# A change to a kernel

A Trainium2 kernel in Tile. Each change is traced through the code before it is run; then its result is given, and at the end why.

## The kernel

This version passes the check below. Parts that the changes do not touch are left out, as marked.

~~~python
from contextlib import ExitStack
import concourse.bass as bass
import concourse.tile as tile
from concourse import mybir
from concourse.bass import ts
from concourse.masks import make_identity
from concourse._compat import with_exitstack
F32 = mybir.dt.float32
I32 = mybir.dt.int32
AF = mybir.ActivationFunctionType
ALU = mybir.AluOpType
AX = mybir.AxisListType
P = 128
B = 32
EPS = 1e-5
WSCALE = 1.0 / 127.0
# ... lines 17 to 39 left out
):
    nc = tc.nc
    N, T, C = x.shape
    HID = w_gate.shape[0]
    NT = T // P
    NF = C // P
# ... lines 46 to 55 stand in the diff
    half = const.tile([P, NS * NT], F32)
# ... lines 57 to 70 stand in the diff
        return t
# ... lines 72 to 89 stand in the diff
            self.gen, self.rate, self.owed = gen, weight / cols, 0.0
            self.over = False
            sides.append(self)
        def run(self, cols):
            self.owed += cols * self.rate
            while self.owed > 0.0 and not self.over:
                w = next(self.gen, self)
                self.over = w is self
                self.owed -= 1.0 if w is None or self.over else w
        def finish(self):
            for _ in self.gen:
                pass
            self.over = True
            if self in sides:
                sides.remove(self)
    def spend(cols):
        for side in sides:
            side.run(cols)
# ... lines 108 to 115 left out
    GC = 3 * C + 1
# ... lines 117 to 119 left out
    lT = const.tile([P, NF, C], F32, name="lT")
    rv = const.tile([P, NF, C], F32, name="rv")
    wl = const.tile([P, C], F32, name="wl")
    obrow = const.tile([P, C], F32, name="obrow")
    sel = const.tile([1, P], F32, name="sel")
# ... lines 125 to 136 stand in the diff
            self.dng = by_feature(dn_g, "dng", nc.sync)
            self.glast = const.tile([P, 1], F32, name="glast")
            nc.sync.dma_start(self.glast, dn_g[C - 1 : C].partition_broadcast(P))
            self.put = wk.tile([P, NF, P], F32, tag="rhs", name="put", bufs=4)
            nc.gpsimd.memset(self.put, 0.0)
            nc.gpsimd.tensor_copy(self.put[:, :, LAST:P], self.dnb.unsqueeze(2))
        def load(self, lo_, hi_):
# ... lines 144 to 159 left out
        def fold(self, lo_, hi_):
            cut = slice(lo_, hi_)
            pb = ps_f.tile([P, 512], F32, tag="mm", name=f"pbias_{lo_}")
            pb = pb[:, : hi_ - lo_]
            for f in range(NF):
                nc.tensor.matmul(
                    pb, lhsT=self.put[:, f, :], rhs=self.gw[f][:, cut],
# ... lines 167 to 178 left out
            nc.vector.tensor_tensor(
                self.wt[NF - 1][:, cut], self.wt[NF - 1][:, cut], pb, ALU.add
            )
        def keys(self):
            self.fold(*CUTS[0])
# ... lines 184 to 190 stand in the diff
                    nc.tensor.transpose(
                        pt[:, ts(f, P)], self.wt[f][:, lo_ + o * P : lo_ + (o + 1) * P], ident
                    )
                nc.scalar.copy(dst[:, o, :], pt[:, :C])
            return dst
        def product(self, dst, leftT, right, name):
            pp = ps_f.tile([P, NF, C], F32, tag="mm", name=f"p{name}")
# ... lines 198 to 204 left out
        def rest(self):
# ... lines 206 to 208 left out
            kT_ = self.turned(C, "wkT")
# ... lines 210 to 216 left out
            pl = ps_f.tile([P, C], F32, tag="mm", name="pwl")
            for f in range(NF):
# ... lines 219 to 221 left out
                nc.tensor.matmul(
                    pl[:, ts(f, P)], lhsT=ones, rhs=spread_[:, f, :], start=True, stop=True
                )
            nc.scalar.copy(wl, pl)
# ... lines 226 to 255 stand in the diff
        for c in range(NT):
            nc.vector.bn_stats(st[:, c, :], src[:, c, :])
            nc.vector.bn_aggr(mv[:, c, :], st[:, c, :])
            yield
        return mv
    def rsqrt(dst, src):
        nc.gpsimd.tensor_tensor(dst, src, neghalf[:, : src.shape[1]], ALU.pow)
    class Norm:
        def __init__(self, src, tag):
            self.src, self.tag = src, tag
            self.st = small.tile(
                [P, NT, nc.vector.BN_STATS_DIM], F32, tag="bnst", name=f"bnst_{tag}"
            )
            self.mv = small.tile(
                [P, NT, nc.vector.BN_AGGR_DIM], F32, tag="bnmv", name=f"bnmv_{tag}"
            )
        def measure(self, c):
            for i in (c, c + 1):
                nc.vector.bn_stats(self.st[:, i, :], self.src[:, i, :])
            for i in (c, c + 1):
                nc.vector.bn_aggr(self.mv[:, i, :], self.st[:, i, :])
            if c + 2 == NT:
                ve = small.tile([P, NT], F32, tag="ve", name=f"ve_{self.tag}")
# ... lines 279 to 292 stand in the diff
        return m.rearrange("p (c g i) -> p g c i", g=NB, c=NT)
    def to_features(src, dst, tag):
        for f in range(NF):
            pt = ps_f.tile([P, 512], F32, tag="mm", name=f"tp_{tag}_{f}")
            for c in range(NT):
                nc.tensor.transpose(pt[:, ts(c, P)], src[:, c, ts(f, P)], ident)
            nc.scalar.copy(grouped(dst[:, f, :]), natural(pt))
        spend(T)
    class Turn:
# ... lines 302 to 309 stand in the diff
            )
            for g in range(NB):
                nc.sync.dma_start(
                    self.way[:, :, g, :].rearrange("q i t -> i q t"),
                    self.blocks[g * B : (g + 1) * B].rearrange("i q c t -> i q (c t)"),
                )
        def fetch(self, dst):
            nc.sync.dma_start(dst, self.way.rearrange("(f q) i g t -> (q i) f (g t)", f=NF))
    def spread(m):
        return m.unsqueeze(1).to_broadcast([P, NT, P])
# ... lines 320 to 329 stand in the diff
            out=vv[:, 1, :], in0=vv[:, 0, :], scalar=EPS, in1=mv[:, :, 1],
            op0=ALU.mult, op1=ALU.add,
        )
        rr = small.tile([P, 2, NT], F32, tag="rr", name=f"rr_{n}")
        rsqrt(rr.rearrange("p a t -> p (a t)"), vv.rearrange("p a t -> p (a t)"))
# ... lines 335 to 345 stand in the diff
        nc.vector.tensor_scalar(left, left, 1.0 / C, None, ALU.mult)
        both = small.tile([P, NT], F32, tag="both", name=f"both_{n}")
        nc.vector.tensor_tensor(both, rr[:, 0, :], rr[:, 1, :], ALU.mult)
        s.r2 = small.tile([P, 2, NT], F32, tag="r2", name=f"r2_{n}", bufs=5)
# ... lines 350 to 353 left out
        for c in range(NT):
            nc.vector.tensor_scalar(
                s.a[:, c, :], s.a[:, c, :], left[:, c : c + 1], rr[:, 0, c : c + 1],
                ALU.subtract, ALU.mult,
            )
# ... lines 359 to 369 stand in the diff
                yield
            t.fetch(s.ag)
        yield
    def rates(s):
        n = s.n
        s.lr = small.tile([P, NT], F32, tag="lr", name=f"lr_{n}", bufs=5)
        for c in range(NT):
            junk = wk.tile([P, C], F32, tag="junk", name=f"jl_{n}_{c}", bufs=1)
            nc.vector.tensor_tensor_reduce(
                out=junk, in0=s.a[:, c, :], in1=wl, scale=1.0, scalar=0.0,
                op0=ALU.mult, op1=ALU.add, accum_out=s.lr[:, c : c + 1],
            )
            yield
        nc.vector.tensor_tensor(s.lr, s.lr, s.r2[:, 0, :], ALU.mult)
        yield
    def to_keys(s):
        to_features(s.a, s.ag, f"a{s.n}")
# ... lines 387 to 394 stand in the diff
                pk, lhsT=wa[:, f, ts(o, P)], rhs=s.ag[:, f, :],
                start=(f == 0), stop=(f == NF - 1),
            )
        nc.scalar.copy(natural(s.kT[:, o, :]), grouped(pk))
        nc.scalar.copy(natural(s.aT[:, o, :]), grouped(s.ag[:, o, :]))
        spend(NF * 512)
    def gram(s, j):
        n = s.n
        if j == 0:
            s.gd = wk.tile([P, NT, P], F32, tag="gd", name=f"gd_{n}", bufs=2)
            s.go = {}
        w = (NT - j) * P
        pg = ps_a.tile([P, 512], F32, tag="mm", name=f"pg_{n}_{j}")
        for f in range(NF):
            nc.tensor.matmul(
                pg[:, :w], lhsT=s.kT[:, f, ts(j, P)], rhs=s.kT[:, f, j * P :],
                start=(f == 0), stop=(f == NF - 1),
            )
# ... lines 413 to 421 stand in the diff
        s.gs = s.gs.rearrange("p b a r -> p b (a r)")
# ... lines 423 to 429 stand in the diff
        for slot, s in enumerate(seqs):
            for j in range(NT):
                junk = wk.tile([P, C], F32, tag="junk", name=f"js_{s.n}_{j}", bufs=1)
                nc.vector.tensor_tensor_reduce(
                    out=junk[:, :P], in0=s.gd[:, j, :], in1=ident, scale=1.0, scalar=0.0,
# ... lines 435 to 441 left out
        yield
        for slot, s in enumerate(seqs):
            s.kn = kn[:, slot, :]
            nc.vector.tensor_tensor(s.kn, s.kn, s.r2[:, 0, :], ALU.mult)
# ... lines 446 to 459 stand in the diff
        nc.vector.tensor_scalar(ndi, di, -1.0, None, ALU.mult)
        nc.vector.tensor_tensor(
# ... lines 462 to 499 stand in the diff
        nc.vector.transpose(x[quarter[1], :, 2, :], s.yb[quarter[1]])
        s.rhs = wk.tile([P, C], F32, tag="rhs", name=f"rhs_{n}_0", bufs=4)
        nc.vector.tensor_scalar(s.rhs, s.a[:, 0, :], s.kn[:, 0:1], None, ALU.mult)
        yield
        pw = ps_a.tile([P, NT, 2, B], F32, tag="mm", name=f"pw_{n}_32")
# ... lines 505 to 513 left out
        py = ps_a.tile([P, NT, B], F32, tag="mm", name=f"py_{n}_32")
# ... lines 515 to 523 left out
        pw = ps_a.tile([P, NT, 2, B], F32, tag="mm", name=f"pw_{n}_64")
# ... lines 525 to 536 left out
        py = ps_a.tile([P, NT, 2 * B], F32, tag="mm", name=f"py_{n}_64")
# ... lines 538 to 540 left out
                start=True, stop=True,
            )
        nc.vector.tensor_copy(y[upper, :, lower], py[upper])
        yield
# ... lines 545 to 551 stand in the diff
            if i == 0:
                rhs = s.rhs
            else:
                rhs = wk.tile([P, C], F32, tag="rhs", name=f"rhs_{n}_{i}", bufs=4)
                pr = ps_a.tile([P, C], F32, tag="mm", name=f"pr_{n}_{i}")
# ... lines 557 to 561 left out
                nc.vector.scalar_tensor_tensor(
                    out=rhs, in0=s.a[:, i, :], scalar=s.kn[:, i : i + 1], in1=pr,
                    op0=ALU.mult, op1=ALU.subtract,
                )
                yield
            pu = ps_a.tile([P, C], F32, tag="mm", name=f"pu_{n}_{i}")
# ... lines 568 to 574 stand in the diff
        for o in range(NF):
            for c in range(nk):
                nc.tensor.matmul(
                    s.pp[:, o, :], lhsT=lhs[:, c, ts(o, P)], rhs=rhs[:, c, :],
# ... lines 579 to 582 left out
    def gather(s):
        yield from contract(s, s.dp, s.a, NT, "f")
        s.fT = wk.tile([P, NF, C], F32, tag="fz", name=f"fT_{s.n}", bufs=4)
        nc.scalar.copy(s.fT, s.pp)
        nc.gpsimd.tensor_copy(s.a[:, :, C - 1 : C], s.hlast)
    def through_values(s):
        yield from contract(s, s.fT, rv, NF, "z")
        s.z = wk.tile([P, NF, C], F32, tag="fz", name=f"z_{s.n}", bufs=4)
        nc.scalar.copy(s.z, s.pp)
    def through_keys(s):
        yield from contract(s, lT, s.z, NF, "m")
        s.m = wk.tile([P, NF, C], F32, tag="fz", name=f"m_{s.n}", bufs=4)
        nc.scalar.copy(s.m[:, : NF - 1, :], s.pp[:, : NF - 1, :])
        nc.vector.tensor_tensor(s.m[:, NF - 1, :], s.pp[:, NF - 1, :], obrow, ALU.add)
    class Project:
        def __init__(self, ps, acc, srcT, w, nk, tag, factor=None):
            self.ps, self.acc, self.srcT, self.w, self.nk, self.tag = ps, acc, srcT, w, nk, tag
            self.factor = factor
        def step(self, c):
            if self.factor is not None or c % 2 == 0:
                self.po = self.ps.tile([P, 2, C], F32, tag="mm", name=f"po_{self.tag}_{c}")
            for f in range(self.nk):
                src = self.srcT[f] if isinstance(self.srcT, list) else self.srcT[:, f, :]
# ... lines 606 to 618 left out
            spend(self.nk * C)
    def answer(s):
        pr = Project(ps_a, s.a, s.aT, s.m, NF, f"d{s.n}", s.r2[:, 0, :])
        s.norm = Norm(s.a, f"m{s.n}")
        for c in range(NT):
# ... lines 624 to 652 stand in the diff
                pa, lhsT=w1s[:, f, ts(o, P)], rhs=s.hT[:, f, :],
                start=(f == 0), stop=(f == NF - 1),
            )
        for c in range(0, NT, NT // 2):
            some = slice(c, c + NT // 2)
            nc.scalar.activation(
                natural(s.act[:, o, :])[:, :, some], grouped(pa)[:, :, some], AF.Relu,
                bias=b1s[:, o : o + 1], scale=1.0,
            )
        spend(NF * 512)
    def mlp_out(s, half_):
        if half_ == 0:
            s.project = Project(ps_f, s.acc, s.act, w2s, NF, f"m{s.n}")
            s.norm = Norm(s.acc, f"f{s.n}")
# ... lines 667 to 708 stand in the diff
        gens = [normalized(s) for s in seqs]
        while gens:
            for gen in list(gens):
# ... lines 712 to 720 stand in the diff
            for gen in list(gens):
                if next(gen, gens) is gens:
                    gens.remove(gen)
# ... lines 724 to 795 stand in the diff
        next(rest)
        whole(through_values(one))
        whole(rest)
        if following:
            prep.finish()
        whole(through_keys(one))
        whole(through_values(two))
# ... lines 803 to 810 stand in the diff
            keys(following[1], 0)
# ... lines 812 to 829 stand in the diff
        b2s = const.tile([P, C], F32, name="b2s")
        nc.scalar.dma_start(b2s, b2.partition_broadcast(P))
        for _ in normalized(first[0]):
            pass
        to_keys(first[0])
        gates.keys()
        for _ in normalized(first[1]):
            pass
        given = new_given(0)
# ... lines 839 to 906 stand in the diff
def kernel(**inputs):
    import numpy as _np
    import concourse.bacc as _bacc
# ... lines 910 to 914 left out
    for name in _INS:
        a = _np.ascontiguousarray(inputs[name])
        arrays[f"in_{name}_dram"] = a
        args.append(nc.dram_tensor(f"in_{name}_dram", a.shape, _mybir.dt.from_np(a.dtype), kind="ExternalInput").ap())
    for i, (shape, dtype) in enumerate(_OUTS):
        dt = _mybir.dt.from_np(_np.dtype(dtype))
        args.append(nc.dram_tensor(f"out_{i}_dram", shape, dt, kind="ExternalOutput").ap())
# ... lines 922 to 926 left out
~~~

## The check

Each version is built for the chip and then run in the instruction-level simulator with its race detector on. The run must end, and the outputs must be finite and agree with the reference within bounds. A version can fail by a data race, a semaphore race, a deadlock, NaN or inf, wrong values, a read of memory that it has not written, or a refusal by the build. The simulator fills memory that was never written with NaN and refuses most reads of bytes that still belong to an earlier tile. Tile gives a tile its slot at its first write; tiles of one tag take their slots in the order in which the code first writes them, while other ready work may be reordered; a deadlock over slots is found when the kernel is built. The race detector takes semaphore waits and drains, with what follows from them, as order. Queue order serves between TensorE's matmuls and transposes, except in the row-tile case below; on another engine it does not order a compute instruction's write after an earlier compute instruction's read, whatever the distance. It also counts as data races, when nothing orders them, two engines on one PSUM bank and 32-partition quadrant, reads included; two matmuls from different row tiles of one tiling mode into one bank and quadrant; and two Pool instructions in which different Q7 cores both read or both write the same 16 partitions, the cores being counted from each operand's start partition. A wait on an engine's compute instruction covers its earlier compute instructions. Most reads of SBUF or PSUM bytes last written under another tensor's name are refused, padding included.

## Change 1, to the kernel above

~~~diff
--- before.py
+++ after.py
@@ -46,10 +46,10 @@
     NH = HID // P
     NB = P // B
     NS = 2
-    NQ = P // (NS * NB * NT)
-    CQ = B // NQ
-    PREPARE = 20 * 1024
+    PLAIN = 12
+    PREPARE = 12 * 1024
     INVERT = 22 * 1024
+    INVERT_FIRST = 14 * 1024
     const = ctx.enter_context(tc.tile_pool(name="const", bufs=1))
     ident = const.tile([P, P], F32)
     make_identity(nc, ident)
@@ -57,14 +57,6 @@
     nc.gpsimd.memset(half, 0.5)
     neghalf = const.tile([P, 2 * NT], F32)
     nc.gpsimd.memset(neghalf, -0.5)
-    own = const.tile([P, CQ, B], F32)
-    nc.gpsimd.memset(own, 0.0)
-    for q in range(NQ):
-        mine = own[q * (P // NQ) : (q + 1) * (P // NQ), :, :]
-        nc.gpsimd.affine_select(
-            out=mine, in_=mine, pattern=[[-1, CQ], [1, B]],
-            compare_op=ALU.not_equal, fill=1.0, base=-q * CQ, channel_multiplier=0,
-        )
     def zeros(shape, name):
         t = const.tile(shape, F32, name=name)
         nc.gpsimd.memset(t, 0.0)
@@ -72,18 +64,36 @@
     xparts = [zeros([P, NT, 3, B], f"xparts{i}") for i in range(NS)]
     wparts = [zeros([P, NT, 2, B], f"wparts{i}") for i in range(NS)]
     yfull = [zeros([P, NT, P], f"yfull{i}") for i in range(NS)]
-    xpool = ctx.enter_context(tc.tile_pool(name="xpool", bufs=2))
     wk = ctx.enter_context(tc.tile_pool(name="wk", bufs=2))
     small = ctx.enter_context(tc.tile_pool(name="small", bufs=4))
     dram = ctx.enter_context(tc.tile_pool(name="dram", bufs=2, space=bass.MemoryType.DRAM))
     ps_a = ctx.enter_context(tc.tile_pool(name="ps_a", bufs=4, space=bass.MemoryType.PSUM))
     ps_f = ctx.enter_context(tc.tile_pool(name="ps_f", bufs=4, space=bass.MemoryType.PSUM))
-    def load_x(n, why="first"):
-        xt = xpool.tile(
-            [P, NT, C], F32, tag=why, name=f"x_{why}_{n}", bufs=2 if why == "first" else 3
-        )
-        nc.sync.dma_start(xt, x[n].rearrange("(c p) d -> p c d", p=P))
-        return xt
+    class Columns:
+        def __init__(self, n):
+            self.nq = P // (n * NT * NB)
+            self.nc = B // self.nq
+            self.unit = const.tile([P, self.nc, B], F32, name=f"unit{n}")
+            first = small.tile([B, self.nc, B], F32, tag="unit", name=f"first{n}", bufs=2)
+            nc.gpsimd.memset(first, 0.0)
+            nc.gpsimd.affine_select(
+                out=first, in_=first, pattern=[[-1, self.nc], [1, B]],
+                compare_op=ALU.not_equal, fill=1.0, base=0, channel_multiplier=-self.nc,
+            )
+            row = dram.tile([self.nq, self.nc, B], F32, name=f"row{n}")
+            nc.gpsimd.dma_start(row, first[: self.nq])
+            nc.gpsimd.dma_start(
+                self.unit, row.unsqueeze(0).to_broadcast([P // self.nq, self.nq, self.nc, B])
+            )
+    columns = Columns(NS)
+    def load_x(n, dst):
+        nc.sync.dma_start(dst, x[n].rearrange("(c p) d -> p c d", p=P))
+    def big(name):
+        return wk.tile([P, NT, C], F32, tag="a", name=name, bufs=8)
+    def load_a(s):
+        if s.a is None:
+            s.a = big(f"a_{s.n}")
+        load_x(s.n, s.a)
     sides = []
     class Side:
         def __init__(self, gen, weight, cols):
@@ -125,12 +135,10 @@
     nc.gpsimd.memset(sel, 0.0)
     nc.gpsimd.memset(sel[:, LAST:P], 1.0)
     class Gates:
-        def __init__(self):
-            self.gw = [
-                wk.tile([P, GC], F32, tag="a", name=f"gw{f}", bufs=4) for f in range(NF)
-            ]
-            self.gb = wk.tile([1, GC], F32, tag="act", name="gb")
-            self.wlast = wk.tile([P, GC], F32, tag="act", name="wlast")
+        def __init__(self, gw):
+            self.gw = gw
+            self.gb = wk.tile([1, GC], F32, tag="feat", name="gb", bufs=4)
+            self.wlast = wk.tile([P, GC], F32, tag="feat", name="wlast", bufs=4)
             self.wt = [wk.tile([P, GC], F32, tag="dp", name=f"wt{f}") for f in range(NF)]
             self.load(*CUTS[0])
             self.dnb = by_feature(dn_b, "dnb", nc.sync)
@@ -184,7 +192,7 @@
             for f in range(NF):
                 nc.scalar.copy(wa[:, f, :], self.wt[f][:, C : 2 * C])
         def turned(self, lo_, name):
-            dst = wk.tile([P, NF, C], F32, tag="hid", name=name, bufs=NH + 1)
+            dst = wk.tile([P, NF, C], F32, tag="hid", name=name, bufs=NS * NH)
             for o in range(NF):
                 pt = ps_f.tile([P, 512], F32, tag="mm", name=f"p{name}_{o}")
                 for f in range(NF):
@@ -226,30 +234,38 @@
         def load_rest(self):
             self.load(*CUTS[1])
             self.load(*CUTS[2])
-            self.ow = wk.tile([P, NF, C], F32, tag="hid", name="ow", bufs=NH + 1)
+            self.ow = wk.tile([P, NF, C], F32, tag="hid", name="ow", bufs=NS * NH)
             nc.scalar.dma_start(self.ow, out_w.rearrange("(c p) o -> p c o", p=P))
             self.obs = wk.tile([P, C], F32, tag="rhs", name="obs", bufs=4)
             nc.scalar.dma_start(self.obs, out_b.partition_broadcast(P))
     wgT = const.tile([P, NF, HID], F32, name="wgT")
     wuT = const.tile([P, NF, HID], F32, name="wuT")
     wdT = const.tile([P, NH, C], F32, name="wdT")
-    def dequant(src, dst, name):
-        rows, cols = src.shape
-        nr, ncl = rows // P, cols // P
-        k = 1024 // cols
-        for r0 in range(0, nr, k):
-            m = min(k, nr - r0)
-            wi = wk.tile([P, m, cols], I32, tag="h", name=f"{name}_i{r0}")
-            nc.sync.dma_start(
-                wi, src[r0 * P : (r0 + m) * P].rearrange("(r p) c -> p r c", p=P)
-            )
-            wf = wk.tile([P, m, cols], F32, tag="hT", name=f"{name}_f{r0}", bufs=3)
-            nc.scalar.mul(wf, wi, WSCALE)
-            for cc in range(ncl):
-                pt = ps_f.tile([P, 512], F32, tag="mm", name=f"{name}_t{cc}_{r0}")
-                for r in range(m):
-                    nc.tensor.transpose(pt[:, ts(r, P)], wf[:, r, ts(cc, P)], ident)
-                nc.scalar.copy(dst[:, cc, r0 * P : (r0 + m) * P], pt[:, : m * P])
+    class Dequant:
+        def __init__(self, src, name, tag, bufs):
+            rows, self.cols = src.shape
+            self.name, self.parts = name, []
+            k = 1024 // self.cols
+            for r0 in range(0, rows // P, k):
+                m = min(k, rows // P - r0)
+                wi = wk.tile([P, m, self.cols], I32, tag=tag, name=f"{name}_i{r0}", bufs=bufs)
+                self.parts.append((r0, m, wi))
+            self.src = src
+        def load(self):
+            for r0, m, wi in self.parts:
+                nc.sync.dma_start(
+                    wi, self.src[r0 * P : (r0 + m) * P].rearrange("(r p) c -> p r c", p=P)
+                )
+        def turn(self, dst):
+            for r0, m, wi in self.parts:
+                wf = wi.bitcast(F32)
+                nc.scalar.mul(wf, wi, WSCALE)
+                for cc in range(self.cols // P):
+                    pt = ps_f.tile([P, 512], F32, tag="mm", name=f"{self.name}_t{cc}_{r0}")
+                    for r in range(m):
+                        nc.tensor.transpose(pt[:, ts(r, P)], wf[:, r, ts(cc, P)], ident)
+                    nc.scalar.copy(dst[:, cc, r0 * P : (r0 + m) * P], pt[:, : m * P])
+                    yield
     def stats(src, tag):
         st = small.tile([P, NT, nc.vector.BN_STATS_DIM], F32, tag="bnst", name=f"bnst_{tag}")
         mv = small.tile([P, NT, nc.vector.BN_AGGR_DIM], F32, tag="bnmv", name=f"bnmv_{tag}")
@@ -279,14 +295,15 @@
                 nc.vector.tensor_scalar(ve, self.mv[:, :, 1], EPS, None, ALU.add)
                 self.r = small.tile([P, NT], F32, tag="r", name=f"r_{self.tag}")
                 rsqrt(self.r, ve)
-        def apply(self):
-            h = wk.tile([P, NT, C], F32, tag="h", name=f"h_{self.tag}")
-            for c in range(NT):
-                nc.vector.tensor_scalar(
-                    h[:, c, :], self.src[:, c, :], self.mv[:, c, 0:1], self.r[:, c : c + 1],
-                    ALU.subtract, ALU.mult,
-                )
-            return h
+                nm = small.tile([P, NT], F32, tag="nmn", name=f"nmn_{self.tag}")
+                nc.vector.tensor_scalar(nm, self.mv[:, :, 0], -1.0, None, ALU.mult)
+                self.mr = small.tile([P, NT], F32, tag="mr", name=f"mr_{self.tag}")
+                nc.gpsimd.tensor_tensor(self.mr, nm, self.r, ALU.mult)
+        def apply(self, c, dst):
+            nc.scalar.activation(
+                dst, self.src[:, c, :], AF.Identity,
+                bias=self.mr[:, c : c + 1], scale=self.r[:, c : c + 1],
+            )
     def grouped(m):
         return m.rearrange("p (g c i) -> p g c i", g=NB, c=NT)
     def natural(m):
@@ -302,8 +319,11 @@
         def __init__(self, tag):
             self.tag = tag
             self.blocks = wk.tile([P, NF * NB, NT, B], F32, tag="turn", name=f"turn_{tag}")
+            self.plain = self.blocks.rearrange("p q c i -> p (q c i)").rearrange(
+                "p (c d) -> p c d", c=NT
+            )
         def chunk(self, src, c):
-            nc.vector.transpose(self.blocks[:, :, c, :], src[:, c, :])
+            nc.vector.transpose(self.blocks[:, :, c, :], src)
         def send(self):
             self.way = dram.tile(
                 [NF * NB, B, NB, P], F32, tag="way", name=f"way_{self.tag}", bufs=4
@@ -320,10 +340,10 @@
     class Seq:
         def __init__(self, n):
             self.n = n
-            self.gd = None
+            self.a = None
     def normalized(s):
         n = s.n
-        mv = yield from stats(s.x, f"a{n}")
+        mv = yield from stats(s.a, f"a{n}")
         vv = small.tile([P, 2, NT], F32, tag="vv", name=f"vv_{n}")
         nc.vector.tensor_scalar(vv[:, 0, :], mv[:, :, 1], EPS, None, ALU.add)
         nc.vector.scalar_tensor_tensor(
@@ -335,11 +355,10 @@
         nm = small.tile([P, NT], F32, tag="nm", name=f"nm_{n}")
         nc.vector.tensor_scalar(nm, mv[:, :, 0], -1.0, None, ALU.mult)
         yield
-        s.a = wk.tile([P, NT, C], F32, tag="a", name=f"a_{n}", bufs=4)
         left = small.tile([P, NT], F32, tag="left", name=f"left_{n}")
         for c in range(NT):
             nc.scalar.activation(
-                s.a[:, c, :], s.x[:, c, :], AF.Identity, bias=nm[:, c : c + 1], scale=1.0,
+                s.a[:, c, :], s.a[:, c, :], AF.Identity, bias=nm[:, c : c + 1], scale=1.0,
                 accum_out=left[:, c : c + 1],
             )
             yield
@@ -359,11 +378,11 @@
             nc.gpsimd.tensor_copy(s.hlast[:, c, :], s.a[:, c, C - 1 : C])
             nc.gpsimd.tensor_copy(s.a[:, c, C - 1 : C], s.r2[:, 1, c : c + 1])
             yield
-        s.ag = wk.tile([P, NF, T], F32, tag="ag", name=f"ag_{n}")
-        if n >= NS:
+        s.ag = wk.tile([P, NF, T], F32, tag="feat", name=f"ag_{n}", bufs=4)
+        if n >= 2 * NS:
             t = Turn(f"a{n}")
             for c in range(NT):
-                t.chunk(s.a, c)
+                t.chunk(s.a[:, c, :], c)
                 yield
             t.send()
             for _ in range(4):
@@ -387,8 +406,11 @@
     def keys(s, o):
         n = s.n
         if o == 0:
-            s.kT = wk.tile([P, NF, T], F32, tag="kT", name=f"kT_{n}", bufs=2)
-            s.aT = wk.tile([P, NF, T], F32, tag="aT", name=f"aT_{n}")
+            s.kT = wk.tile([P, NF, T], F32, tag="ka", name=f"kT_{n}")
+            early = n // NS == 1
+            s.aT = wk.tile(
+                [P, NF, T], F32, tag="a" if early else "aT", name=f"aT_{n}", bufs=8 if early else 2
+            )
         pk = ps_a.tile([P, 512], F32, tag="mm", name=f"pk_{n}_{o}")
         for f in range(NF):
             nc.tensor.matmul(
@@ -413,9 +435,9 @@
         nc.scalar.copy(s.gd[:, j, :], pg[:, 0:P])
         if j < NT - 1:
             s.go[j] = wk.tile([P, w - P], F32, tag=f"go{j}", name=f"go_{n}_{j}", bufs=2)
-            nc.vector.tensor_copy(s.go[j], pg[:, P:w])
+            nc.scalar.copy(s.go[j], pg[:, P:w])
         spend(NF * w)
-    def give(s, given, slot):
+    def give(s, given):
         s.gs = wk.tile([P, NT, 2, B], F32, tag="gs", name=f"gs_{s.n}")
         second = s.gd.rearrange("p b (a h r) -> p b a h r", h=2, r=B)[:, :, :, 1, :]
         nc.scalar.copy(s.gs, second)
@@ -423,7 +445,7 @@
         for i in range(NB):
             rows = slice(i * B, (i + 1) * B)
             nc.sync.dma_start(
-                given[slot, :, i].rearrange("b r c -> r b c"), s.gd[rows, :, rows]
+                given[:, i].rearrange("b r c -> r b c"), s.gd[rows, :, rows]
             )
     def norms(g, seqs):
         ss = small.tile([P, NS, NT], F32, tag="ss", name=f"ss_{g}", bufs=2)
@@ -446,14 +468,16 @@
         yield
     def invert(g, given, seqs):
         blocks = wk.tile([P, B, B], F32, tag="blocks", name=f"blocks_{g}", bufs=1)
-        rows = P // NQ
-        for q in range(NQ):
-            nc.sync.dma_start(
-                blocks[q * rows : (q + 1) * rows], given.rearrange("s b i r c -> (s b i) r c")
-            )
+        n, nq, ncol = len(seqs), columns.nq, columns.nc
+        nc.sync.dma_start(
+            blocks,
+            given.rearrange("s b i r c -> (s b i) (r c)").unsqueeze(1).to_broadcast(
+                [n * NT * NB, nq, B * B]
+            ),
+        )
         flat = blocks.rearrange("p i j -> p (i j)")
         diag = flat[:, 0 : B * B : B + 1]
-        yield 3 * B
+        yield 14 * B
         di = small.tile([P, B], F32, tag="di", name=f"di_{g}", bufs=2)
         nc.vector.reciprocal(di, diag)
         ndi = small.tile([P, B], F32, tag="ndi", name=f"ndi_{g}", bufs=2)
@@ -462,38 +486,36 @@
             blocks, blocks, ndi.unsqueeze(2).to_broadcast([P, B, B]), ALU.mult
         )
         nc.vector.memset(diag, 1.0)
-        xc = wk.tile([P, CQ, B], F32, tag="xc", name=f"xc_{g}")
-        nc.vector.tensor_tensor(xc, own, di.unsqueeze(1).to_broadcast([P, CQ, B]), ALU.mult)
+        xc = wk.tile([P, ncol, B], F32, tag="xc", name=f"xc_{g}")
+        nc.vector.tensor_tensor(
+            xc, columns.unit, di.unsqueeze(1).to_broadcast([P, ncol, B]), ALU.mult
+        )
         yield 4 * B
         for i in range(1, B):
-            t = wk.tile([P, CQ, B], F32, tag="xt", name=f"xt_{g}_{i}")
+            t = wk.tile([P, ncol, B], F32, tag="xt", name=f"xt_{g}_{i}")
             nc.vector.tensor_tensor(
                 t[:, :, : i + 1], xc[:, :, : i + 1],
-                blocks[:, i, : i + 1].unsqueeze(1).to_broadcast([P, CQ, i + 1]), ALU.mult,
+                blocks[:, i, : i + 1].unsqueeze(1).to_broadcast([P, ncol, i + 1]), ALU.mult,
             )
             nc.vector.tensor_reduce(xc[:, :, i], t[:, :, : i + 1], axis=AX.X, op=ALU.add)
             yield B + i
-        found = dram.tile([NS, NT, NB, B, B], F32, tag="found", name=f"found_{g}")
-        for q in range(NQ):
-            nc.sync.dma_start(
-                found.rearrange("s b i c r -> (s b i) c r")[:, q * CQ : (q + 1) * CQ, :],
-                xc[q * rows : (q + 1) * rows],
-            )
-        for slot, s in enumerate(seqs):
-            s.slot = slot
+        found = dram.tile([n, NT, NB, B, B], F32, tag=f"found{n}", name=f"found_{g}")
+        nc.sync.dma_start(
+            found.rearrange("s b i (q c) r -> (s b i q) (c r)", q=nq),
+            xc.rearrange("p c r -> p (c r)"),
+        )
+        for k, s in enumerate(seqs):
             s.yb = wk.tile([P, NT, B], F32, tag="yb", name=f"yb_{s.n}")
-            nc.sync.dma_start(
-                s.yb, found[slot].rearrange("b i c r -> (i c) b r")
-            )
-        for s in seqs:
+            nc.sync.dma_start(s.yb, found[k].rearrange("b i c r -> (i c) b r"))
+        for k, s in enumerate(seqs):
             for i in range(NB):
                 mine = slice(i * B, (i + 1) * B)
                 nc.sync.dma_start(
-                    yfull[s.slot][mine, :, mine], found[s.slot, :, i].rearrange("b c r -> c b r")
+                    yfull[s.n % NS][mine, :, mine], found[k, :, i].rearrange("b c r -> c b r")
                 )
     def merge(s):
         n = s.n
-        x, w, y = xparts[s.slot], wparts[s.slot], yfull[s.slot]
+        x, w, y = xparts[s.n % NS], wparts[s.n % NS], yfull[s.n % NS]
         quarter = [slice(i * B, (i + 1) * B) for i in range(NB)]
         nc.vector.transpose(x[quarter[0], :, 0, :], s.yb[quarter[0]])
         nc.vector.transpose(x[quarter[2], :, 1, :], s.yb[quarter[2]])
@@ -545,7 +567,7 @@
     def solve(s):
         n = s.n
         yield from merge(s)
-        yi = yfull[s.slot]
+        yi = yfull[s.n % NS]
         p_ = wk.tile([P, NT - 1, C], F32, tag="p", name=f"p_{n}")
         s.dp = wk.tile([P, NT, C], F32, tag="dp", name=f"dp_{n}")
         for i in range(NT):
@@ -568,7 +590,7 @@
             nc.tensor.matmul(pu, lhsT=yi[:, i, :], rhs=rhs, start=True, stop=True)
             if i < NT - 1:
                 nc.scalar.copy(p_[:, i, :], pu)
-            nc.vector.tensor_scalar(s.dp[:, i, :], pu, s.lr[:, i : i + 1], None, ALU.mult)
+            nc.scalar.mul(s.dp[:, i, :], pu, s.lr[:, i : i + 1])
             yield
     def contract(s, lhs, rhs, nk, name):
         s.pp = ps_a.tile([P, NF, C], F32, tag="mm", name=f"p{name}_{s.n}")
@@ -624,29 +646,39 @@
             pr.step(c)
             if c % 2 == 1:
                 s.norm.measure(c - 1)
+    def by_tensor(s, stage):
+        return s.n < NS or (stage == "f" and s.n >= N - NS)
     def normed(s, stage):
-        s.h = s.norm.apply()
-        if NS <= s.n < N - NS:
-            s.turn = Turn(f"{stage}{s.n}")
+        t = Turn(f"{stage}{s.n}")
+        s.turn = t
+        if by_tensor(s, stage):
             for c in range(NT):
-                s.turn.chunk(s.h, c)
-            s.turn.send()
+                s.norm.apply(c, t.plain[:, c, :])
+            return
+        for c in range(NT):
+            h = wk.tile([P, C], F32, tag="h", name=f"h_{stage}{s.n}_{c}", bufs=3)
+            s.norm.apply(c, h)
+            t.chunk(h, c)
+        t.send()
     def turned(s, stage):
-        s.hT = wk.tile([P, NF, T], F32, tag="hT", name=f"hT_{stage}{s.n}", bufs=3)
-        if NS <= s.n < N - NS:
+        s.hT = wk.tile([P, NF, T], F32, tag="feat", name=f"hT_{stage}{s.n}", bufs=4)
+        if by_tensor(s, stage):
+            to_features(s.turn.plain, s.hT, f"{stage}{s.n}")
+        else:
             s.turn.fetch(s.hT)
-        else:
-            to_features(s.h, s.hT, f"{stage}{s.n}")
+    def fetch_residual(s):
+        s.xt = wk.tile([P, NT, C], F32, tag="x", name=f"x_{s.n}")
+        load_x(s.n, s.xt)
+        nc.gpsimd.tensor_tensor(
+            s.xt, s.xt, b2s.unsqueeze(1).to_broadcast([P, NT, C]), ALU.add
+        )
     def residual(s):
-        s.acc = s.xb
-        nc.vector.tensor_tensor(
-            s.acc, s.acc, b2s.unsqueeze(1).to_broadcast([P, NT, C]), ALU.add
-        )
-        nc.vector.tensor_tensor(s.acc, s.acc, s.a, ALU.add)
+        s.acc = s.a
+        nc.vector.tensor_tensor(s.acc, s.acc, s.xt, ALU.add)
     def mlp_in(s, o):
         n = s.n
         if o == 0:
-            s.act = wk.tile([P, NF, T], F32, tag="act", name=f"act_{n}", bufs=2)
+            s.act = wk.tile([P, NF, T], F32, tag="ka", name=f"act_{n}")
         pa = ps_f.tile([P, 512], F32, tag="mm", name=f"pa_{n}_{o}")
         for f in range(NF):
             nc.tensor.matmul(
@@ -667,42 +699,37 @@
         for c in (2 * half_, 2 * half_ + 1):
             s.project.step(c)
         s.norm.measure(2 * half_)
-    def gate(s, o):
-        if o == 0:
+    def gated(seqs):
+        for s in seqs:
             s.hid = []
-        pg = ps_f.tile([P, 512], F32, tag="mm", name=f"pgate_{s.n}_{o}")
-        for f in range(NF):
-            nc.tensor.matmul(
-                pg, lhsT=wgT[:, f, ts(o, P)], rhs=s.hT[:, f, :],
-                start=(f == 0), stop=(f == NF - 1),
-            )
-        g = wk.tile([P, T], F32, tag="hid", name=f"hid_{s.n}_{o}", bufs=NH + 1)
-        nc.scalar.activation(natural(g), grouped(pg), AF.Silu)
-        s.hid.append(g)
-        spend(NF * 512)
-    def up(s, o):
-        pu = ps_f.tile([P, 512], F32, tag="mm", name=f"pup_{s.n}_{o}")
-        for f in range(NF):
-            nc.tensor.matmul(
-                pu, lhsT=wuT[:, f, ts(o, P)], rhs=s.hT[:, f, :],
-                start=(f == 0), stop=(f == NF - 1),
-            )
-        hid = natural(s.hid[o])
-        nc.vector.tensor_tensor(hid, hid, grouped(pu), ALU.mult)
-        spend(NF * 512)
+            for o in range(NH):
+                g = wk.tile([P, T], F32, tag="hid", name=f"hid_{s.n}_{o}", bufs=NS * NH)
+                s.hid.append(g)
+                for name, w in ("gate", wgT), ("up", wuT):
+                    pp = ps_f.tile([P, 512], F32, tag="mm", name=f"p{name}_{s.n}_{o}")
+                    for f in range(NF):
+                        nc.tensor.matmul(
+                            pp, lhsT=w[:, f, ts(o, P)], rhs=s.hT[:, f, :],
+                            start=(f == 0), stop=(f == NF - 1),
+                        )
+                        spend(512)
+                        if f == NF - 1:
+                            if name == "gate":
+                                nc.scalar.activation(natural(g), grouped(pp), AF.Silu)
+                            else:
+                                nc.vector.tensor_tensor(natural(g), natural(g), grouped(pp), ALU.mult)
+                            yield
     def down(s, c):
         if c == 0:
             s.project = Project(ps_f, s.acc, s.hid, wdT, NH, f"f{s.n}")
         s.project.step(c)
         if c == NT - 1:
             nc.sync.dma_start(out[s.n].rearrange("(c p) d -> p c d", p=P), s.acc)
-    def gated_units(s):
-        for o in range(NH):
-            yield lambda o=o: gate(s, o)
-            yield lambda o=o: up(s, o)
-    def down_units(s):
-        for c in range(NT):
-            yield lambda c=c: down(s, c)
+    def downs(seqs):
+        for s in seqs:
+            for c in range(NT):
+                down(s, c)
+                yield
     n_pairs = N // NS
     pairs = [[Seq(g * NS + i) for i in range(NS)] for g in range(n_pairs)]
     def prepare(seqs):
@@ -712,9 +739,8 @@
                 if next(gen, gens) is gens:
                     gens.remove(gen)
                 yield
-        if seqs[0].n:
-            for s in seqs:
-                yield from rates(s)
+        for s in seqs:
+            yield from rates(s)
     def solution(seqs):
         gens = [solve(s) for s in seqs]
         while gens:
@@ -724,72 +750,128 @@
             yield
     def new_given(g):
         return dram.tile([NS, NT, NB, B, B], F32, tag="given", name=f"given_{g}")
-    def gram_phase(g, new, old, downs):
-        given = new_given(g)
+    def gram_phase(new, old, given):
         gram(new[0], 0)
         turned(old[1], "m")
         for j in range(1, NT):
             gram(new[0], j)
-        give(new[0], given, 0)
+        give(new[0], given[0])
         residual(old[0])
         for j in range(NT):
             gram(new[1], j)
-        give(new[1], given, 1)
-        mlp_in(old[0], 0)
-        mlp_in(old[0], 1)
+        give(new[1], given[1])
         residual(old[1])
-        mlp_out(old[0], 0)
-        mlp_out(old[0], 1)
-        return given
-    def mlp_phase(old, downs):
-        for u in downs[:1]:
-            u()
-        normed(old[0], "f")
-        for u in downs[1:2]:
-            u()
-        mlp_in(old[1], 0)
-        mlp_in(old[1], 1)
-        for u in downs[2:3]:
-            u()
-        turned(old[0], "f")
-        mlp_out(old[1], 0)
-        mlp_out(old[1], 1)
-        for u in downs[3:]:
-            u()
-    def last_mlp(old, downs):
-        turned(old[0], "m")
-        mlp_in(old[0], 0)
-        mlp_in(old[0], 1)
-        residual(old[0])
-        for u in downs[:2]:
-            u()
-        mlp_out(old[0], 0)
-        mlp_out(old[0], 1)
-        turned(old[1], "m")
-        mlp_in(old[1], 0)
-        normed(old[0], "f")
-        mlp_in(old[1], 1)
-        residual(old[1])
-        for u in downs[2:]:
-            u()
-        mlp_out(old[1], 0)
-        turned(old[0], "f")
-        mlp_out(old[1], 1)
-    def gated_phase(old, following):
-        prep = None
-        for i, u in enumerate([*gated_units(old[0]), *down_units(old[0])]):
-            if i == 2 * NH and following:
-                prep = Side(prepare(following), 2 * 31, PREPARE)
-            u()
-            if i == 1:
-                normed(old[1], "f")
-            if i == 6:
-                turned(old[1], "f")
-        return prep
+    def middle(old, older, following):
+        one, two = old
+        rest = downs(older) if older else iter(())
+        more = lambda k: [next(rest, None) for _ in range(k)]
+        mlp_in(one, 0)
+        mlp_in(one, 1)
+        more(1)
+        mlp_out(one, 0)
+        mlp_out(one, 1)
+        mlp_in(two, 0)
+        mlp_in(two, 1)
+        normed(one, "f")
+        more(1)
+        mlp_out(two, 0)
+        mlp_out(two, 1)
+        more(1)
+        turned(one, "f")
+        normed(two, "f")
+        if following:
+            for s in following:
+                load_a(s)
+        more(5)
+    def last_middle(old, older):
+        one, two = old
+        rest = downs(older)
+        more = lambda k: [next(rest, None) for _ in range(k)]
+        more(2)
+        turned(two, "m")
+        residual(one)
+        more(2)
+        residual(two)
+        mlp_in(one, 0)
+        mlp_in(one, 1)
+        more(1)
+        mlp_out(one, 0)
+        mlp_out(one, 1)
+        mlp_in(two, 0)
+        mlp_in(two, 1)
+        normed(one, "f")
+        more(1)
+        mlp_out(two, 0)
+        mlp_out(two, 1)
+        turned(one, "f")
+        normed(two, "f")
+        more(2)
+    def first_values(seqs, following, inverse, given):
+        one, two = seqs
+        for _ in normalized(following[1]):
+            pass
+        gates.rest()
+        for _ in norms(0, seqs):
+            pass
+        for _ in inverse:
+            pass
+        for s in seqs:
+            for _ in rates(s):
+                pass
+        for s in following:
+            to_keys(s)
+            for o in range(NF):
+                keys(s, o)
+        pb = ps_f.tile([P, NF], F32, tag="mm", name="pb1")
+        for o in range(NF):
+            for f in range(NF):
+                nc.tensor.matmul(
+                    pb[:, o : o + 1], lhsT=w1s[:, f, ts(o, P)], rhs=mnb[:, f : f + 1],
+                    start=(f == 0), stop=(f == NF - 1),
+                )
+        nc.vector.tensor_tensor(b1s, b1s, pb, ALU.add)
+        for f in range(NF):
+            nc.vector.tensor_scalar(w1s[:, f, :], w1s[:, f, :], mng[:, f : f + 1], None, ALU.mult)
+        turns = [d.turn(dst) for d, dst in quantized]
+        for turn in turns[:2]:
+            for _ in turn:
+                pass
+        turns = turns[2]
+        for _ in solution(seqs):
+            next(turns, None)
+        for _ in turns:
+            pass
+        for s in seqs:
+            fetch_residual(s)
+        whole = lambda gen: [None for _ in gen]
+        whole(gather(one))
+        whole(gather(two))
+        gram(following[0], 0)
+        whole(through_values(one))
+        gram(following[0], 1)
+        whole(through_values(two))
+        gram(following[0], 2)
+        whole(through_keys(one))
+        gram(following[0], 3)
+        give(following[0], given[0])
+        answer(one)
+        whole(through_keys(two))
+        normed(one, "m")
+        answer(two)
+        gram(following[1], 0)
+        turned(one, "m")
+        gram(following[1], 1)
+        normed(two, "m")
+        gram(following[1], 2)
+        gram(following[1], 3)
+        give(following[1], given[1])
+        for s in following:
+            for _ in rates(s):
+                pass
     def values_phase(seqs, following, prep):
         one, two = seqs
         for s in seqs:
-            s.xb = load_x(s.n, "again")
+            fetch_residual(s)
         whole = lambda gen: [None for _ in gen]
         whole(gather(one))
         rest = gather(two)
@@ -803,8 +885,8 @@
         answer(one)
         if following:
             keys(following[0], 0)
+            whole(through_keys(two))
             normed(one, "m")
-            whole(through_keys(two))
             keys(following[0], 1)
             answer(two)
             turned(one, "m")
@@ -812,18 +894,31 @@
             normed(two, "m")
             keys(following[1], 1)
         else:
+            whole(through_keys(two))
             normed(one, "m")
-            whole(through_keys(two))
             answer(two)
+            turned(one, "m")
             normed(two, "m")
-    with tc.manual_schedule(engines={mybir.EngineType.PE, mybir.EngineType.DVE, mybir.EngineType.SP}):
+    with tc.manual_schedule(engines={
+        mybir.EngineType.PE, mybir.EngineType.DVE, mybir.EngineType.Activation, mybir.EngineType.SP
+    }):
         first = pairs[0]
-        first[0].x = load_x(0)
-        gates = Gates()
-        first[1].x = load_x(1)
+        gw = [wk.tile([P, GC], F32, tag="a", name=f"gw{f}", bufs=8) for f in range(NF)]
+        quantized = [
+            (Dequant(w_down, "wd", "a", 8), wdT),
+            (Dequant(w_gate, "wg", "turn", 2), wgT),
+            (Dequant(w_up, "wu", "x", 2), wuT),
+        ]
+        load_a(first[0])
+        gates = Gates(gw)
+        load_a(first[1])
         gates.load_rest()
+        for s in pairs[1]:
+            load_a(s)
         w1s = matrix(w1, "w1s")
         w2s = matrix(w2, "w2s")
+        for d, _ in quantized:
+            d.load()
         b1s = by_feature(b1, "b1s", nc.scalar)
         mng = by_feature(mn_g, "mng", nc.scalar)
         mnb = by_feature(mn_b, "mnb", nc.scalar)
@@ -839,68 +934,58 @@
         for i, s in enumerate(first):
             if i:
                 to_keys(s)
+                for _ in normalized(pairs[1][0]):
+                    pass
             for o in range(NF):
                 keys(s, o)
             for j in range(NT):
                 gram(s, j)
-            give(s, given, i)
-        old, downs = None, []
+            give(s, given[i])
+        inverse = invert(0, given, first)
+        next(inverse)
+        older = old = None
         for g in range(n_pairs):
             new = pairs[g]
             following = pairs[g + 1] if g + 1 < n_pairs else None
-            if old:
-                given = gram_phase(g, new, old, downs)
+            prep = None
+            if not old:
+                given = new_given(1)
+                first_values(new, following, inverse, given)
+            else:
+                if older:
+                    given = new_given(g)
+                    gram_phase(new, old, given)
+                else:
+                    turned(old[1], "m")
+                    for s in old:
+                        residual(s)
                 kn_side = Side(norms(g, new), 10, 4 * 1024)
-                inv_side = Side(invert(g, given, new), B * (4 + 3 * B // 2), INVERT - (0 if downs else HID * NT * 2))
-                mlp_phase(old, downs)
-                if following:
-                    for s in following:
-                        s.x = load_x(s.n)
-                prep = gated_phase(old, following)
-                units = gated_units(old[1])
-                downs = list(down_units(old[1]))
-            else:
-                kn_side = Side(norms(g, new), 10, 4 * 1024)
-                gates.rest()
-                pb = ps_f.tile([P, NF], F32, tag="mm", name="pb1")
-                for o in range(NF):
-                    for f in range(NF):
-                        nc.tensor.matmul(
-                            pb[:, o : o + 1], lhsT=w1s[:, f, ts(o, P)], rhs=mnb[:, f : f + 1],
-                            start=(f == 0), stop=(f == NF - 1),
-                        )
-                nc.vector.tensor_tensor(b1s, b1s, pb, ALU.add)
-                for f in range(NF):
-                    nc.vector.tensor_scalar(w1s[:, f, :], w1s[:, f, :], mng[:, f : f + 1], None, ALU.mult)
-                inv_side = Side(invert(g, given, new), B * (4 + 3 * B // 2), INVERT)
-                next(inv_side.gen)
-                dequant(w_gate, wgT, "wg")
-                dequant(w_up, wuT, "wu")
-                dequant(w_down, wdT, "wd")
-                for s in following:
-                    s.x = load_x(s.n)
+                inv_side = Side(
+                    invert(g, given, new), B * (4 + 3 * B // 2),
+                    INVERT if older else INVERT_FIRST,
+                )
+                middle(old, older, following)
+                work = gated(old)
+                for i in range(PLAIN):
+                    next(work)
+                    if i == 5:
+                        turned(old[1], "f")
                 inv_side.finish()
-                for s in new:
-                    for _ in rates(s):
-                        pass
-                units = iter(())
-                prep = Side(prepare(following), 2 * 31, PREPARE)
-            kn_side.finish()
-            inv_side.finish()
-            for _ in solution(new):
-                u = next(units, None)
-                if u:
-                    u()
-                elif not old:
-                    spend(1024)
-            for u in units:
-                u()
-            values_phase(new, following, prep)
-            old = new
-        last_mlp(old, downs)
-        gated_phase(old, None)
-        for u in [*gated_units(old[1]), *down_units(old[1])]:
-            u()
+                kn_side.finish()
+                for i, _ in enumerate(solution(new)):
+                    next(work, None)
+                    if i == 3 and following:
+                        prep = Side(prepare(following), 2 * 31, PREPARE)
+                for _ in work:
+                    pass
+                values_phase(new, following, prep)
+            older, old = old, new
+        last_middle(old, older)
+        for i, _ in enumerate(gated(old)):
+            if i == 5:
+                turned(old[1], "f")
+        for _ in downs(old):
+            pass
 _PARTS = ['x', 'dn_g', 'dn_b', 'gates_w', 'gates_b', 'lr_w', 'lr_b', 'out_w', 'out_b', 'mn_g', 'mn_b', 'w1', 'b1', 'w2', 'b2']
 _INS = ['L0_attn_' + p for p in _PARTS] + ['L0_ffn_w_gate', 'L0_ffn_w_up', 'L0_ffn_w_down']
 _OUTS = [((32, 512, 256), 'float32')]
~~~

### Trace

1. Hunks in order.
- Constants: `NQ`, `CQ` go; `PLAIN`, `INVERT_FIRST` come. `own` is removed.
- `Columns` adds `unit`, a small tile `first` and DRAM `row`; `xpool` goes; `load_x`, `big`, `load_a` fill tag `a` (8 bufs).
- `Gates` takes `gw`; `gb`, `wlast` move to tag `feat` (4); `hid` gets `NS * NH`.
- `Dequant` uses tags `a`, `turn`, `x` and a bitcast.
- `Norm.apply` moves to ACT with `mr`; `Turn` gains `plain`.
- `normalized` works in place; `kT` and `act` share tag `ka` (2); the early `aT` uses tag `a`.
- `gram`, `solve` copies move to ACT; `give`, `invert`, `merge` are re-indexed.
- `residual` uses tag `x`; `gated`, `downs`, `middle`, `last_middle`, `first_values` restructure the loop; ACT joins the manual engines.

2. Does `unit` match `blocks`? nq = 128/(2·4·4) = 4 and nc = 8. `affine_select` forms r − c − 8p, so `first[p,c,r]` is 1 at r = 8p + c. `first[: self.nq]` is four rows. The broadcast [32,4,8,32] puts row q at partition 4a + q. `blocks` takes `(s b i)` broadcast over 4, so partition 4·(sbi) + q. `found` is stored as `(s b i q) (c r)`, column 8q + c. The three agree.

3. Are those DMAs legal? The source [32,4,1024] meets destination [128,32,32]; both hold 131072 elements. The destination's partitions stay in dim 0, and the zero step is on the source side only. The Trainium skill permits a repeating source. Its DMA page also reports DRAM copies whose two sides split their dims differently, so differing shapes are expressible to the hardware. Whether the builder insists on equal shapes is not printed; this stays a residual risk.

4. Does `first` to `row` to `unit` have an order? Both DMAs go through tiles that Tile tracks, `row` being a DRAM tile like `given`. The memset and select start at partition 0 on the same 32 partitions, so the Q7 cores match.

5. Tag `a`, 8 slots of 4096 B. The size of HID is not printed, but `INVERT - INVERT_FIRST` = 8192 equals two sequences of downs, NH·256·4·2, which suggests NH = 4. First writes: gw0, gw1, a_0 to a_3, wd (one part, `[P,2,512]`), then aT_2 in slot eight. aT_3 needs a free slot: `gates.rest()` precedes `to_keys(s)` and `keys`, so the gw tiles have ended. At g=1 `load_a` brings a_4, a_5: held are a_0 to a_3, aT_2, aT_3, six, plus two makes eight; wd and gw are done.

6. Trip g=2: `load_a(following)` comes before `more(5)`, so a_0 and a_1 are not yet output. Do a_6, a_7 find slots? aT_2 and aT_3 were last read by `answer` in g=1, so two slots are free. At g=3 the free pair is a_0, a_1, whose eight downs ran in g=2 (1+1+1+5). A middle trip holds older, old, new, following: 4·2 = 8. The last trip loads nothing.

7. Tag `feat`, 4: gb, wlast, ag_0, ag_1. ag_2 is made in `normalized` but first written in `to_keys` in `first_values`, after `keys` read ag_0. Then hT_m0, hT_m1, hT_f0, hT_f1 each follow a retired tile. ag_4, ag_5 come after `solution`, when hT_m0, hT_m1 are spent by `mlp_in`. hT_m2 follows the end of `work`, which retires hT_f0.

8. Tag `ka`, 2: kT_0, kT_1; kT_2, kT_3 follow `gram` of the first pair; act_0, act_1 follow `give(following[1], ...)`. kT_4 in `values_phase` follows `mlp_out(one)`. In `gram_phase` both grams precede `mlp_in`, so act_2 finds kT_4 retired.

9. Tag `turn`, 2: wg, m0, m1. wg is turned in `turns[:2]` before `normed`. f0 and f1 follow `turned(old[1], "m")`; a4 and a5 follow `turned(old[1], "f")` at i == 5, since `prep` starts later. Tag `x`: wu is exhausted before `fetch_residual`; x_2 follows `residual` of both old sequences.

10. Tag `hid`, 8: `gated(old)` needs eight after `downs(older)` has run fully: 1+1+1+5 in `middle`, 2+2+1+1+2 in `last_middle`. `turned(old[1], "f")` at i == 5 precedes the ninth unit, the first that reads its hT.

11. Tag `aT`: is aT_4 blocked? aT_0 ended with `answer(one)` in g=0. For aT_6, `answer(one)` precedes `keys(following[0], 0)`. Early sequences 2 and 3 are keyed before the first answers, and those are exactly the ones moved to tag `a`. Tags `gd`, `go`, `gs`: `gram(following[0], 0)` follows `solution(seqs)`.

12. Values: `normalized` overwrites x in `s.a`; does the residual still get x? `fetch_residual` reloads x and adds `b2s` on Pool, SBUF only; `residual` adds it to `s.a`. Both old branches call it before `mlp_out` sets `Norm(s.acc, ...)`. `apply` gives r·x + (−mean·r), the same affine; `mr` is written in `measure` before use.

13. Rates: pairs 0 and 1 get them in `first_values` after `gates.rest()` writes `wl`; later pairs in `prepare`. `lr` with 5 slots holds lr_2, lr_3, lr_4 and lr_5. `given` at g=1 is still `new_given(1)`, which `give` filled. `prep` exists whenever `following` does, provided `solution` yields four times; its `solve` yields at least once per block, four alone.

14. ACT in program order: every tag's reuse above follows its last reader in code order, so a fourth ordered queue adds no cycle. `nc.scalar.mul(wf, wi, WSCALE)` works in place on 4-byte elements of one tile, so no other tensor's name appears. `nc.scalar.mul(..., s.lr[:, i : i + 1])` uses a per-partition scale, which ACTIVATE takes. PSUM: ACT now makes both reads of `pu`, so no second engine reads that bank there. One `po` from `downs` stays open across `mlp_out`, holding one of four `ps_f` slots.

15. SBUF: 4 KiB slots fall from 24 to 20, `hid` grows 6 KiB and `h` is 3 KiB; the total shrinks.

16. No printed line leads to a fault. The riskiest new access is the load of a_6 before pair 0 is output, closed by aT_2 and aT_3 ending at `answer` in g=1. The remaining doubt is the build's view of the differently split broadcast DMAs and of the bitcast tile. The version should pass.

Verdict before the run: it passes the check (chance of passing: 77 in 100).

### Result

The version passed the check. It also gave the right result on a Trainium2 chip.

## Why change 1 passed

A near version deadlocked:

~~~text
DeadlockException: Deadlock detected!
Tile wd_f0_743 (needed by I-744, InstActivation from kernel.py::261) is waiting for a slot of tag 'ka' of pool 'wk' (bufs=2); all of that tag's slots are held by kT_2_699, kT_3_723.
Tile x_0_963 (needed by I-964, InstDMACopy from kernel.py::89) is waiting for a slot of tag 'x' of pool 'wk' (bufs=2); all of that tag's slots are held by wu_i0_121, wu_i4_122.
If the tiles on a line above must be live at the same time, raise bufs= for their tag or give some of them another tag.
  line 1007, in kernel: with _tile.TileContext(nc) as tc:
~~~

From that version to this one (the hunks that bear on the fault; 6 others are left out):

~~~diff
--- before.py
+++ after.py
@@ -258,5 +259,5 @@
         def turn(self, dst):
             for r0, m, wi in self.parts:
-                wf = wk.tile([P, m, self.cols], F32, tag="ka", name=f"{self.name}_f{r0}")
+                wf = wi.bitcast(F32)
                 nc.scalar.mul(wf, wi, WSCALE)
                 for cc in range(self.cols // P):
~~~

The likeliest place to break was the weight conversion inside `first_values`. By then `keys` has written kT_2 and kT_3, which fill both slots of tag `ka`. They are read by `gram(following[0], 0)` and the later grams, which the code writes after `solution(seqs)`. A conversion tile that needed a `ka` slot would wait for them.

The near version did this with `wf = wk.tile([P, m, self.cols], F32, tag="ka", ...)`. The message names wd_f0_743 (I-744, an InstActivation at line 261, which by the hunk's numbering is the `nc.scalar.mul`) waiting while kT_2_699 and kT_3_723 hold the tag. PE and Activation are manually scheduled, so the weight transposes stand ahead of the grams that would free the slots. The second line follows: wu is turned later, so wu_i0_121 and wu_i4_122 keep both slots of `x`, and x_0_963 cannot load.

The passing line is `wf = wi.bitcast(F32)`: scaling in place needs no new slot. Draining `turns` before `fetch_residual` then frees `x`.

The deciding rule comes from the message and the stated check: a tile's first write needs a free slot, and a cycle is found while building. The near version therefore gave no program for a chip. That this line alone cures it is not run.

The trace in hindsight. The forecast was right. Step 14 saw the in-place multiply and step 9 the exhausted wu, but step 8 never said that a conversion tile in `ka` would deadlock.

Step 5 is false: "suggests NH = 4" and "wd (one part, `[P,2,512]`)". wu_i0 and wu_i4 show five to eight row blocks in `w_up`, so NH is not 4; HID is 768 and NH is 6; wd is two `[P,1,768]` parts, filling all eight `a` slots. aT_2 and aT_3 then reuse the gw slots. Its order is off too: `load_a(first[0])` writes a_0 before `Gates(gw)` can write gw0.

Step 10 is false: "needs eight" should be twelve, and "the ninth unit" the thirteenth.

Step 15 is false: "`hid` grows 6 KiB" should be 10 KiB. With `h` at 3 and `first` at 2 against 16 saved, the total still shrinks, by about 1 KiB.

Step 5 rested on a guess. The result settles step 3's DMA shapes and step 16's bitcast doubt.

To carry over. When a change shares a pool tag between a conversion tile and long-lived tiles under a manual schedule, check at the conversion's first write which tiles hold the slots and whether their last readers are written after it. Take tile counts from printed shapes, not from tuning constants.
